# A change to a kernel

A Trainium2 kernel in Tile for eight cores. Each change is traced through the code before it is run; then its result is given, and at the end why.

## The inputs

From the reference program:

~~~python
kernel_name = 'mk_flamingo_gated_d1_seqx_r4_b3d528'
~~~

The reference program's inputs, by name, type and shape, before any split over the cores:

~~~text
x: bfloat16 [4, 512, 256]
ctx_1024: bfloat16 [4, 512, 256]
g_xattn: bfloat16 [1]
g_ffn: bfloat16 [1]
L0_xattn_W_kv: bfloat16 [256, 512]
L0_xattn_W_q: bfloat16 [256, 256]
L0_xattn_W_proj: bfloat16 [256, 256]
L0_xattn_b_proj: bfloat16 [256]
L0_ffn_gate_w: bfloat16 [8, 256]
L0_ffn_w_up: bfloat16 [8, 768, 256]
L0_ffn_w_down: bfloat16 [8, 256, 384]
L0_ffn_sg_gate: bfloat16 [384, 256]
L0_ffn_sg_up: bfloat16 [384, 256]
L0_ffn_sg_down: bfloat16 [256, 384]
~~~

## The kernel

This version passes the check below.

~~~python
import concourse.bass as bass
from concourse import bass_isa, mybir
from concourse.masks import make_identity
BF = mybir.dt.bfloat16
F32 = mybir.dt.float32
ALU = mybir.AluOpType
ACT = mybir.ActivationFunctionType
EPS = 1e-5
SUM_LO = 1e-25
SUM_HI = 1e30
CORES = ("core_a", "core_b", "hbm")
def input_shard_spec():
    return {
        "x": (("core_a", "core_b"), "hbm", None),
        "ctx_1024": (("core_a", "core_b"), None, None),
        "L0_ffn_w_up": (CORES, None, None),
        "L0_ffn_w_down": (CORES, None, None),
    }
def kernel(tc, ins, outs):
    with (
        tc.sbuf_pool(name="const", bufs=1) as cp,
        tc.sbuf_pool(name="work", bufs=2) as wp,
        tc.psum_pool(name="ps_s", bufs=2) as ps_s,
        tc.psum_pool(name="ps_acc", bufs=2) as ps_acc,
        tc.psum_pool(name="ps_w", bufs=2) as ps_w,
        tc.manual_schedule(engines={mybir.EngineType.PE, mybir.EngineType.Activation, mybir.EngineType.DVE, mybir.EngineType.Pool}),
    ):
        body(tc, ins, outs, cp, wp, ps_s, ps_acc, ps_w)
def body(tc, ins, outs, cp, wp, ps_s, ps_acc, ps_w):
    nc = tc.nc
    V, G, A, T, S = nc.vector, nc.gpsimd, nc.scalar, nc.tensor, nc.sync
    out = outs[0]
    n = 128
    def load(eng, shape, src, name):
        t = cp.tile(shape, BF, name=name)
        eng.dma_start(out=t[:], in_=src)
        return t
    x_src = ins["x"][0].rearrange("(t p) d -> p t d", p=128)
    ctx_src = ins["ctx_1024"][0].rearrange("(t p) d -> p t d", p=128)
    kv_src = ins["L0_xattn_W_kv"][:].rearrange("(t p) d -> p t d", p=128)
    x_sb = cp.tile([128, 2, 256], BF, name="x_sb")
    ctx_sb = cp.tile([128, 4, 256], BF, name="ctx_sb")
    wkv = cp.tile([128, 2, 512], BF, name="wkv")
    S.dma_start(out=x_sb[:, 0], in_=x_src[:, 0])
    A.dma_start(out=ctx_sb[:, 0:2], in_=ctx_src[:, 0:2])
    S.dma_start(out=wkv[:, :, 0:256], in_=kv_src[:, :, 0:256])
    A.dma_start(out=ctx_sb[:, 2:4], in_=ctx_src[:, 2:4])
    wq = load(S, [128, 2, 256], ins["L0_xattn_W_q"][:].rearrange("(t p) d -> p t d", p=128), "wq")
    S.dma_start(out=wkv[:, :, 256:512], in_=kv_src[:, :, 256:512])
    S.dma_start(out=x_sb[:, 1], in_=x_src[:, 1])
    up_e = load(S, [128, 6, 256], ins["L0_ffn_w_up"][0].rearrange("(t p) d -> p t d", p=128), "up_e")
    dn_e = load(S, [128, 2, 384], ins["L0_ffn_w_down"][0].rearrange("(t p) f -> p t f", p=128), "dn_e")
    gate_s = load(S, [128, 3, 256], ins["L0_ffn_sg_gate"][:].rearrange("(t p) d -> p t d", p=128), "gate_s")
    up_s = load(S, [128, 3, 256], ins["L0_ffn_sg_up"][:].rearrange("(t p) d -> p t d", p=128), "up_s")
    dn_s = load(S, [128, 2, 384], ins["L0_ffn_sg_down"][:].rearrange("(t p) f -> p t f", p=128), "dn_s")
    wp_sb = load(S, [128, 2, 256], ins["L0_xattn_W_proj"][:].rearrange("(t p) d -> p t d", p=128), "wp_sb")
    bp = load(S, [128, 256], ins["L0_xattn_b_proj"][:].partition_broadcast(128), "bp")
    xb = cp.tile([128, 2, 256], F32, name="xb")
    gw = cp.tile([128, 256], BF, name="gw")
    G.memset(gw[:], 0.0)
    S.dma_start(out=gw[0:8], in_=ins["L0_ffn_gate_w"][:])
    gg = cp.tile([128, 2], BF, name="gg")
    S.dma_start(out=gg[:, 0:1], in_=ins["g_xattn"][:].partition_broadcast(128))
    S.dma_start(out=gg[:, 1:2], in_=ins["g_ffn"][:].partition_broadcast(128))
    ident = cp.tile([128, 128], BF, name="ident")
    make_identity(nc, ident[:])
    nhalf = cp.tile([128, 2], F32, name="nhalf")
    G.memset(nhalf[:], -0.5)
    warm = cp.tile([128, 2], F32, name="warm")
    A.activation(out=warm[:], in_=nhalf[:], func=ACT.Exp)
    mask = cp.tile([128, 8], F32, name="mask")
    G.memset(mask[:], 1.0)
    G.affine_select(out=mask[:], in_=mask[:], compare_op=ALU.is_ge, fill=0.0, base=0, pattern=[[-16, 8]], channel_multiplier=1)
    G.affine_select(out=mask[:], in_=mask[:], compare_op=ALU.is_ge, fill=0.0, base=15, pattern=[[16, 8]], channel_multiplier=-1)
    maskb = cp.tile([128, 8], BF, name="maskb")
    G.tensor_copy(maskb[:], mask[:])
    zer = cp.tile([128, 512], BF, name="zer")
    V.memset(zer[:], 0.0)
    Vp = cp.tile([128, 4, 16, 32], BF, name="Vp")
    sf = cp.tile([128, 4, 512], F32, name="sf")
    pr = cp.tile([128, 4, 512], BF, name="pr")
    mx2 = cp.tile([128, 2, 512], F32, name="mx2")
    oT = cp.tile([128, 128], BF, name="oT")
    onesb = cp.tile([128, 128], BF, name="onesb")
    G.memset(onesb[:], 1.0)
    Va = cp.tile([128, 4, 16, 17], BF, name="Va")
    G.memset(Va[:, :, :, 16:17], 1.0)
    th = cp.tile([128, 2], F32, name="th")
    def rstd_of(mv, k):
        rs = wp.tile([128, 2], F32, name="rs")
        V.tensor_scalar(rs[:, 0:k], mv[:, 0:k, 1], EPS, None, ALU.add)
        G.tensor_tensor(rs[:, 0:k], rs[:, 0:k], nhalf[:, 0:k], ALU.pow)
        return rs
    xn = cp.tile([128, 2, 256], BF, name="xn")
    ln = {}
    def ln1a(t):
        st = wp.tile([128, 1, 6], F32, name="st")
        mv = wp.tile([128, 1, 2], F32, name="mv")
        V.bn_stats(st[:, 0], x_sb[:, t])
        V.bn_aggr(mv[:, 0], st[:, 0])
        ln[t] = mv, rstd_of(mv, 1)
    def ln1b(t):
        mv, rs1 = ln[t]
        V.tensor_scalar(xn[:, t], x_sb[:, t], mv[:, 0, 0:1], rs1[:, 0:1], ALU.subtract, ALU.mult)
    ctxT = cp.tile([128, 2, 512], BF, name="ctxT")
    def ctrans(kh):
        pt = ps_s.tile([128, 2, 2, 128], BF, name="pt", tag="s")
        for k in range(2):
            for c in range(2):
                T.transpose(pt[:, c, k], ctx_sb[:, 2 * kh + k, c * 128 : (c + 1) * 128], ident[:])
        A.copy(ctxT[:, :, kh * 256 : (kh + 1) * 256], pt[:].rearrange("p c k q -> p c (k q)"))
    xnT = cp.tile([128, 2, 256], BF, name="xnT")
    KT = cp.tile([128, 2, 512], BF, name="KT")
    QT = cp.tile([128, 2, 256], BF, name="QT")
    QTm = cp.tile([128, 2, 8, 256], BF, name="QTm")
    def kproj(g, lo, hi, eng):
        pk = ps_w.tile([128, 512], F32, name="pk", tag="w")
        for c in range(2):
            T.matmul(pk[:, lo:hi], lhsT=wkv[:, c, g * 128 : (g + 1) * 128], rhs=ctxT[:, c, lo:hi], start=c == 0, stop=c == 1)
        (A.copy if eng is A else V.tensor_copy)(KT[:, g, lo:hi], pk[:, lo:hi])
    def xtrans(t):
        pt = ps_w.tile([128, 2, 128], BF, name="pt", tag="w")
        for c in range(2):
            T.transpose(pt[:, c], xn[:, t, c * 128 : (c + 1) * 128], ident[:])
        V.tensor_copy(xnT[:, :, t * n : (t + 1) * n], pt[:])
    def qproj(g):
        pq = ps_acc.tile([128, n], F32, name="pq", tag="acc")
        for c in range(2):
            T.matmul(pq[:], lhsT=wq[:, c, g * 128 : (g + 1) * 128], rhs=xnT[:, c, 0:n], start=c == 0, stop=c == 1)
        return pq
    def qproj1():
        pq = ps_w.tile([128, 2, n], F32, name="pq1", tag="w")
        for g in range(2):
            for c in range(2):
                T.matmul(pq[:, g], lhsT=wq[:, c, g * 128 : (g + 1) * 128], rhs=xnT[:, c, n:], start=c == 0, stop=c == 1)
        V.tensor_copy(QT[:, :, n:], pq[:])
    def qmask(g, t, hq, eng, src=None):
        sl = slice(t * n, (t + 1) * n)
        src = QT[:, g, sl] if src is None else src[:]
        hs = slice(4 * hq, 4 * hq + 4)
        eng.tensor_tensor(QTm[:, g, hs, sl], src.unsqueeze(1).to_broadcast([128, 4, n]), maskb[:, hs].unsqueeze(2).to_broadcast([128, 4, n]), ALU.mult)
    def vproj(kk):
        pv = ps_w.tile([128, 2, 256], F32, name="pv", tag="w")
        for j in range(2):
            k = 2 * kk + j
            for c in range(2):
                T.matmul(pv[:, j], lhsT=ctxT[:, c, k * 128 : (k + 1) * 128], rhs=wkv[:, c, 256:512], start=c == 0, stop=c == 1)
        V.tensor_copy(Va[:, 2 * kk : 2 * kk + 2, :, 0:16], pv[:].rearrange("p j (h d) -> p j h d", d=16))
    pes = {}
    Os = [None, None]
    def sunit(ti, u, go=True):
        q, kh = divmod(u, 2)
        g, hq = divmod(q, 2)
        s = ps_s.tile([128, 2, 4, n], F32, name="s", tag="s")
        for j in range(2):
            k = 2 * kh + j
            T.matmul(s[:, j], lhsT=KT[:, g, k * 128 : (k + 1) * 128], rhs=QTm[:, g, 4 * hq : 4 * hq + 4, ti * n : (ti + 1) * n], start=True, stop=True)
        pes[ti, u] = s
        if go:
            eunit(ti, u)
    def eunit(ti, u):
        s = pes[ti, u]
        pe = wp.tile([128, 2, 4, n], BF, name="pe", bufs=8)
        A.activation(out=pe[:], in_=s[:], func=ACT.Exp, scale=0.25)
        pes[ti, u] = pe
    def pvunit(ti, q):
        if q == 0:
            Os[ti] = ps_acc.tile([128, 16, 17], F32, name="O", tag="acc")
        for hh in range(4):
            h = 4 * q + hh
            for k in range(4):
                T.matmul(Os[ti][:, h], lhsT=pes[ti, 2 * q + k // 2][:, k % 2, hh], rhs=Va[:, k, h], start=k == 0, stop=k == 3)
    mine = [cp.tile([128, 768], BF, name=f"mine{k}") for k in range(3)]
    wall = [cp.tile([128, 8, 768], BF, name=f"wall{k}") for k in range(3)]
    wsh = cp.tile([128, 3, 768], BF, name="wsh")
    ofin = [cp.tile([128, 256], BF, name=f"ofin{k}") for k in range(2)]
    oall = [cp.tile([128, 8, 256], BF, name=f"oall{k}") for k in range(2)]
    PIECES = [(0, 0, 128)] + [(1, lo, lo + 32) for lo in (0, 32, 64, 96)]
    gT = cp.tile([128, 2, 8], BF, name="gT")
    def wpiece(dst, gate, up, dn, ft, evac=True):
        pw = ps_w.tile([128, 6, 128], BF, name="pw", tag="w")
        for gu, src in ((0, gate), (1, up)):
            for c in range(2):
                T.transpose(pw[:, 2 * gu + c], src[:, ft, c * 128 : (c + 1) * 128], ident[:])
        for c in range(2):
            T.transpose(pw[:, 4 + c], dn[:, c, ft * 128 : (ft + 1) * 128], ident[:])
        if evac:
            V.tensor_copy(dst, pw[:].rearrange("p a b -> p (a b)"))
        return pw
    with tc.collective(
        replica_groups=[list(range(8))],
        shared_outs=[w[:] for w in wall] + [oall[k][lo:hi] for k, lo, hi in PIECES],
        sems=8,
    ) as cc:
        def own(ft):
            wpiece(mine[ft][:], up_e[:, 0:3], up_e[:, 3:6], dn_e, ft)
            inc = cc.remote_dma_broadcast_einops(wall[ft][:], mine[ft][:], remote_sem=cc.sems[ft], repeat="R p f -> S p R f")
            cc.wait_inc(cc.sems[ft], inc, acquire=[wall[ft][:]])
        def shared(ft, evac=True):
            return wpiece(wsh[:, ft], gate_s, up_s, dn_s, ft, evac)
        def shared_evac(ft, pw):
            V.tensor_copy(wsh[:, ft], pw[:].rearrange("p a b -> p (a b)"))
        def gates():
            pg = ps_w.tile([128, 2, 128], BF, name="pg", tag="w")
            for c in range(2):
                T.transpose(pg[:, c], gw[:, c * 128 : (c + 1) * 128], ident[:])
            V.tensor_copy(gT[:], pg[:, :, 0:8])
        x1s = [cp.tile([128, 256], F32, name=f"x1_{k}") for k in range(2)]
        xTs = [cp.tile([128, 2, n], BF, name=f"xT_{k}") for k in range(2)]
        xcs = [cp.tile([128, 8, 2, n], BF, name=f"xc_{k}") for k in range(2)]
        combs = [cp.tile([128, 8], BF, name=f"comb_{k}") for k in range(2)]
        tmp = {}
        def check(ti):
            sums = Os[ti][:, :, 16]
            cl = wp.tile([128, 16], F32, name="cl")
            V.tensor_scalar(cl[:], sums, SUM_LO, SUM_HI, ALU.max, ALU.min)
            bad = wp.tile([128, 16], BF, name="bad")
            V.tensor_tensor(bad[:], cl[:], sums, ALU.not_equal)
            tmp["bad", ti] = bad
        def flag(ti):
            pn = ps_w.tile([128, 16], F32, name="pn", tag="w")
            T.matmul(pn[:], lhsT=onesb[:], rhs=tmp["bad", ti][:], start=True, stop=True)
            fl = wp.tile([1, 1], mybir.dt.int32, name="fl")
            V.tensor_reduce(fl[:], pn[0:1, :], axis=mybir.AxisListType.X, op=ALU.max)
            tmp["fl", ti] = fl
        def guard(ti):
            reg = nc.values_load(tmp["fl", ti][0:1, 0:1], engines=[mybir.EngineType.PE, mybir.EngineType.Activation, mybir.EngineType.DVE, mybir.EngineType.Pool])
            with tc.If(reg != 0):
                exact(ti, tmp[ti])
        def exact(ti, On):
            ps = ps_w.tile([128, 512], F32, name="ps", tag="w")
            V.memset(Vp[:], 0.0)
            V.tensor_copy(Vp[:, :, :, 0:17], Va[:])
            for q in range(4):
                g, hq = divmod(q, 2)
                for k in range(4):
                    T.matmul(ps[:], lhsT=KT[:, g, k * 128 : (k + 1) * 128], rhs=QTm[:, g, 4 * hq : 4 * hq + 4, ti * n : (ti + 1) * n], start=True, stop=True)
                    V.tensor_copy(sf[:, k], ps[:])
                V.tensor_tensor(mx2[:], sf[:, 0:2], sf[:, 2:4], ALU.max)
                V.tensor_tensor(mx2[:, 0], mx2[:, 0], mx2[:, 1], ALU.max)
                G.partition_all_reduce(mx2[:, 1], mx2[:, 0], 128, bass_isa.ReduceOp.max)
                V.tensor_tensor(sf[:], sf[:], mx2[:, 1].unsqueeze(1).to_broadcast([128, 4, 512]), ALU.subtract)
                A.activation(out=sf[:], in_=sf[:], func=ACT.Tanh, scale=0.125)
                V.tensor_scalar(sf[:], sf[:], -1.0, 1.0, ALU.mult, ALU.add)
                V.reciprocal(sf[:], sf[:])
                V.tensor_scalar(pr[:], sf[:], 2.0, -1.0, ALU.mult, ALU.add)
                for k in range(4):
                    T.matmul(ps[:], lhsT=Vp[:, k, 4 * q : 4 * q + 4], rhs=pr[:, k], start=k == 0, stop=k == 3)
                for h in range(4):
                    V.tensor_copy(oT[32 * h : 32 * h + 32], ps[32 * h : 32 * h + 32, h * n : (h + 1) * n])
                pt = ps[:, 0:128].rearrange("p (h d) -> p h d", d=32)
                T.matmul(ps[:, 0:128], lhsT=oT[:], rhs=ident[:], start=True, stop=True)
                rx = wp.tile([128, 4, 1], F32, name="rx")
                V.reciprocal(rx[:], pt[:, :, 16:17])
                V.tensor_tensor(On[:, q * 64 : (q + 1) * 64].rearrange("p (h d) -> p h d", d=16), pt[:, :, 0:16], rx[:].to_broadcast([n, 4, 16]), ALU.mult)
        def mid1r(ti):
            rec = wp.tile([128, 16, 1], F32, name="rec")
            V.reciprocal(rec[:], Os[ti][:, :, 16:17])
            tmp[ti] = rec
        def mid1(ti):
            O = Os[ti]
            rec = tmp[ti]
            On = wp.tile([128, 256], BF, name="On")
            V.tensor_tensor(On[:].rearrange("p (h d) -> p h d", d=16), O[:, :, 0:16], rec[:].to_broadcast([n, 16, 16]), ALU.mult)
            tmp[ti] = On
        def copyT(ti, dst, src):
            (V.tensor_copy if ti == 0 else A.copy)(dst, src)
        def mid1b(ti):
            pt = ps_w.tile([128, 2, 128], BF, name="pt2", tag="w")
            for c in range(2):
                T.transpose(pt[:, c], tmp[ti][:, c * 128 : (c + 1) * 128], ident[:])
            OnT = wp.tile([128, 2, n], BF, name="OnT")
            copyT(ti, OnT[:], pt[:])
            tmp[ti] = OnT
        def mid2(ti):
            pp = ps_w.tile([128, 256], F32, name="pp", tag="w")
            for c in range(2):
                T.matmul(pp[:], lhsT=tmp[ti][:, c], rhs=wp_sb[:, c], start=c == 0, stop=c == 1)
            x1 = x1s[ti]
            V.scalar_tensor_tensor(x1[:], pp[:], th[:, 0:1], xb[:, ti], ALU.mult, ALU.add)
        def mid2s(ti):
            x1 = x1s[ti]
            st2 = wp.tile([128, 1, 6], F32, name="st2")
            mv2 = wp.tile([128, 1, 2], F32, name="mv2")
            V.bn_stats(st2[:, 0], x1[:])
            V.bn_aggr(mv2[:, 0], st2[:, 0])
            rs2 = rstd_of(mv2, 1)
            tmp[ti] = mv2, rs2
        def mid2b(ti):
            mv2, rs2 = tmp[ti]
            x1 = x1s[ti]
            xn2 = wp.tile([128, 256], BF, name="xn2")
            V.tensor_scalar(xn2[:], x1[:], mv2[:, 0, 0:1], rs2[:, 0:1], ALU.subtract, ALU.mult)
            tmp[ti] = xn2
        def mid3(ti):
            pt = ps_w.tile([128, 2, 128], BF, name="pt3", tag="w")
            for c in range(2):
                T.transpose(pt[:, c], tmp[ti][:, c * 128 : (c + 1) * 128], ident[:])
            V.tensor_copy(xTs[ti][:], pt[:])
        def mid4(ti):
            pl = ps_w.tile([128, 8], F32, name="pl", tag="w")
            for c in range(2):
                T.matmul(pl[:], lhsT=xTs[ti][:, c], rhs=gT[:, c], start=c == 0, stop=c == 1)
            m8 = wp.tile([128, 8], F32, name="m8")
            V.max(m8[:], pl[:])
            nb = wp.tile([128, 1], F32, name="nb")
            V.tensor_scalar(nb[:], m8[:, 0:1], m8[:, 1:2], -0.5, ALU.add, ALU.mult)
            sel = wp.tile([128, 8], F32, name="sel")
            V.tensor_scalar(sel[:], pl[:], m8[:, 1:2], 0.5, ALU.is_ge, ALU.mult)
            sg = wp.tile([128, 8], F32, name="sg")
            A.activation(out=sg[:], in_=pl[:], func=ACT.Tanh, bias=nb[:])
            tmp[ti] = sg, sel
        def mid4b(ti):
            sg, sel = tmp[ti]
            V.scalar_tensor_tensor(combs[ti][:], sg[:], 1.0, sel[:], ALU.add, ALU.mult)
        def mid5(ti, hf, mult=True):
            pc = ps_w.tile([128, 4, n], F32, name="pc", tag="w")
            for q in range(4):
                e = 4 * hf + q
                T.matmul(pc[:, q], lhsT=combs[ti][:, e : e + 1].to_broadcast([n, 128]), rhs=ident[:], start=True, stop=True)
            tmp["pc", ti, hf] = pc
            if not mult:
                return
            for k in range(2):
                mid5k(ti, hf, k)
        def mid5k(ti, hf, ep):
            pc = tmp["pc", ti, hf]
            V.tensor_tensor(
                xcs[ti][:, 4 * hf + 2 * ep : 4 * hf + 2 * ep + 2],
                pc[:, 2 * ep : 2 * ep + 2].unsqueeze(2).to_broadcast([128, 2, 2, n]),
                xTs[ti][:].unsqueeze(1).to_broadcast([128, 2, 2, n]),
                ALU.mult,
            )
        order = [(8, f) for f in range(3)] + [(e, f) for lo in (0, 4) for f in range(3) for e in range(lo, lo + 4)]
        Ys = [None, None]
        hhs = {}
        done = [0, 0]
        def W(e, f):
            return wsh[:, f] if e == 8 else wall[f][:, e]
        def gu_mm(ti, us, big):
            ug = g_mm(ti, us, big)
            u_mm(ti, ug)
            return ug
        def g_mm(ti, us, big=True):
            m = 4 if big else 2
            gu = (ps_s if big else ps_w).tile([128, 2, m, n], F32, name="gu", tag="s" if big else "w")
            for ui, (e, f) in enumerate(us):
                w = W(e, f)
                for k in range(2):
                    T.matmul(gu[:, 0, ui], lhsT=w[:, k * 128 : (k + 1) * 128], rhs=xTs[ti][:, k], start=k == 0, stop=k == 1)
            return us, gu
        def u_mm(ti, ug):
            us, gu = ug
            for ui, (e, f) in enumerate(us):
                w = W(e, f)
                for k in range(2):
                    r = xTs[ti][:, k] if e == 8 else xcs[ti][:, e, k]
                    T.matmul(gu[:, 1, ui], lhsT=w[:, 256 + k * 128 : 256 + (k + 1) * 128], rhs=r, start=k == 0, stop=k == 1)
        def silu(ug):
            us, gu = ug
            nu = len(us)
            h1 = wp.tile([128, 4, n], F32, name="h1", bufs=3)
            A.activation(out=h1[:, :nu], in_=gu[:, 0, :nu], func=ACT.Silu)
            return us, gu, h1
        def mul(ug):
            us, gu, h1 = ug
            nu = len(us)
            hh = wp.tile([128, 4, n], BF, name="hh", bufs=4)
            V.tensor_tensor(hh[:, :nu], h1[:, :nu], gu[:, 1, :nu], ALU.mult)
            return us, hh
        def silu_t(ug):
            us, gu = ug
            nu = len(us)
            tt = wp.tile([128, 4, n], F32, name="tt")
            A.activation(out=tt[:, :nu], in_=gu[:, 0, :nu], func=ACT.Tanh, scale=0.5)
            return us, gu, tt
        def mul_t(ug):
            us, gu, tt = ug
            nu = len(us)
            hh = wp.tile([128, 4, n], BF, name="hh", bufs=4)
            h1 = wp.tile([128, 4, n], F32, name="h1", bufs=3)
            V.scalar_tensor_tensor(h1[:, :nu], tt[:, :nu], 1.0, gu[:, 0, :nu], ALU.add, ALU.mult)
            V.scalar_tensor_tensor(hh[:, :nu], h1[:, :nu], 0.5, gu[:, 1, :nu], ALU.mult, ALU.mult)
            return us, hh
        def y_unit(ti, uh):
            us, hh = uh
            if Ys[ti] is None:
                Ys[ti] = ps_acc.tile([128, 256], F32, name="Y", tag="acc")
            for ui, (e, f) in enumerate(us):
                T.matmul(Ys[ti][:], lhsT=hh[:, ui], rhs=W(e, f)[:, 512:768], start=done[ti] == 0, stop=done[ti] == 26)
                done[ti] += 1
        def fin(ti):
            V.scalar_tensor_tensor(ofin[ti][:], Ys[ti][:], th[:, 1:2], x1s[ti][:], ALU.mult, ALU.add)
            dst = out.rearrange("b (h t) d -> t (b h) d", h=2)
            for j, (k, lo, hi) in enumerate(PIECES):
                if k == ti:
                    inc = cc.remote_dma_broadcast_einops(oall[k][lo:hi], ofin[k][lo:hi], remote_sem=cc.sems[3 + j], repeat="R p f -> S p R f")
                    cc.wait_inc(cc.sems[3 + j], inc, acquire=[oall[k][lo:hi]])
                    S.dma_start(out=dst[k * n + lo : k * n + hi], in_=oall[k][lo:hi])
        def spin(k):
            dm = ps_acc.tile([128, 512], F32, name="dm", tag="acc")
            for _ in range(k):
                T.matmul(dm[:], lhsT=zer[:, 0:128], rhs=zer[:], start=True, stop=True)
        spin(6)
        ln1a(0)
        ln1b(0)
        ctrans(0)
        ctrans(1)
        xtrans(0)
        kproj(0, 0, 256, A)
        pq = qproj(0)
        kproj(0, 256, 512, A)
        qmask(0, 0, 0, V, pq)
        pq1 = qproj(1)
        V.tensor_copy(QT[:, 1, 0:n], pq1[:])
        sunit(0, 0)
        qmask(0, 0, 1, V, pq)
        sunit(0, 1)
        ln1a(1)
        kproj(1, 0, 512, V)
        ln1b(1)
        qmask(1, 0, 0, G)
        qmask(1, 0, 1, G)
        sunit(0, 2)
        vproj(0)
        sunit(0, 3)
        vproj(1)
        xtrans(1)
        sunit(0, 4)
        sunit(0, 5)
        own(0)
        pvunit(0, 0)
        qproj1()
        sunit(0, 6)
        for g in range(2):
            for hq in range(2):
                qmask(g, 1, hq, V if g + hq == 0 else G)
        pvunit(0, 1)
        own(1)
        sunit(0, 7)
        A.activation(out=th[:], in_=gg[:], func=ACT.Tanh)
        for t in range(2):
            G.tensor_scalar(xb[:, t], bp[:], th[:, 0:1], None, ALU.mult)
            G.tensor_tensor(xb[:, t], xb[:, t], x_sb[:, t], ALU.add)
        gates()
        own(2)
        sunit(1, 0)
        pvunit(0, 2)
        sunit(1, 1)
        pvunit(0, 3)
        check(0)
        mid1r(0)
        sunit(1, 2)
        flag(0)
        mid1(0)
        p0 = shared(0, False)
        guard(0)
        mid1b(0)
        shared_evac(0, p0)
        sunit(1, 3)
        mid2(0)
        mid2s(0)
        pvunit(1, 0)
        sunit(1, 4)
        shared(1)
        sunit(1, 5)
        pvunit(1, 1)
        sunit(1, 6)
        mid2b(0)
        mid3(0)
        p2 = shared(2, False)
        mid4(0)
        shared_evac(2, p2)
        sunit(1, 7)
        pvunit(1, 2)
        mid4b(0)
        u0 = g_mm(0, order[0:3])
        mid5(0, 0)
        u_mm(0, u0)
        u0 = silu(u0)
        groups = [order[i : i + 4] for i in range(3, 27, 4)]
        g = g_mm(0, groups[0])
        pvunit(1, 3)
        u_mm(0, g)
        g = silu(g)
        u0 = mul(u0)
        h0 = mul(g)
        mid5(0, 1, False)
        g1 = silu(gu_mm(0, groups[1], True))
        y_unit(0, u0)
        check(1)
        mid1r(1)
        flag(1)
        mid1(1)
        y_unit(0, h0)
        g2 = silu(gu_mm(0, groups[2], True))
        guard(1)
        mid1b(1)
        h1 = mul(g1)
        mid5k(0, 1, 0)
        mid5k(0, 1, 1)
        y_unit(0, h1)
        g3 = silu(gu_mm(0, groups[3], True))
        h2 = mul(g2)
        mid2(1)
        h3 = mul(g3)
        mid2s(1)
        y_unit(0, h2)
        g4 = silu(gu_mm(0, groups[4], True))
        y_unit(0, h3)
        h4 = mul(g4)
        mid2b(1)
        g5 = silu(gu_mm(0, groups[5], True))
        mid3(1)
        y_unit(0, h4)
        mid4(1)
        groups = [order[0:3]] + [order[i : i + 4] for i in range(3, 23, 4)]
        a = silu(gu_mm(1, groups[0], True))
        mid4b(1)
        prev = mul(g5)
        mid5(1, 0)
        b = g_mm(1, groups[1])
        y_unit(0, prev)
        u_mm(1, b)
        b = silu(b)
        a = mul(a)
        fin(0)
        b = mul(b)
        c = g_mm(1, groups[2])
        y_unit(1, a)
        u_mm(1, c)
        c = mul(silu(c))
        mid5(1, 1, False)
        mid5k(1, 1, 0)
        mid5k(1, 1, 1)
        y_unit(1, b)
        d = gu_mm(1, groups[3], True)
        d = mul(silu(d))
        y_unit(1, c)
        prev = d
        for us in groups[4:]:
            cur = mul(silu(gu_mm(1, us, True)))
            y_unit(1, prev)
            prev = cur
        e0 = mul(silu(gu_mm(1, order[23:25], False)))
        e1 = mul(silu(gu_mm(1, order[25:27], False)))
        y_unit(1, prev)
        y_unit(1, e0)
        y_unit(1, e1)
        fin(1)
~~~

## The check

Each version is built for the chip and then run in the instruction-level simulator with its race detector on. The run must end, and the outputs must be finite and agree with the reference within bounds. A version can fail by a data race, a semaphore race, a deadlock, NaN or inf, wrong values, a read of memory that it has not written, or a refusal by the build. The simulator fills memory that was never written with NaN and refuses most reads of bytes that still belong to an earlier tile. Tile gives a tile its slot at its first write; tiles of one tag take their slots in the order in which the code first writes them, while other ready work may be reordered; a deadlock over slots is found when the kernel is built.

## Change 1, to the kernel above

~~~diff
--- before.py
+++ after.py
@@ -86,6 +86,7 @@
     Va = cp.tile([128, 4, 16, 17], BF, name="Va")
     G.memset(Va[:, :, :, 16:17], 1.0)
     th = cp.tile([128, 2], F32, name="th")
+    hth = cp.tile([128, 1], F32, name="hth")
     def rstd_of(mv, k):
         rs = wp.tile([128, 2], F32, name="rs")
         V.tensor_scalar(rs[:, 0:k], mv[:, 0:k, 1], EPS, None, ALU.add)
@@ -207,8 +208,8 @@
             V.tensor_copy(gT[:], pg[:, :, 0:8])
         x1s = [cp.tile([128, 256], F32, name=f"x1_{k}") for k in range(2)]
         xTs = [cp.tile([128, 2, n], BF, name=f"xT_{k}") for k in range(2)]
-        xcs = [cp.tile([128, 8, 2, n], BF, name=f"xc_{k}") for k in range(2)]
-        combs = [cp.tile([128, 8], BF, name=f"comb_{k}") for k in range(2)]
+        accs = [cp.tile([128, 256], F32, name=f"acc_{k}") for k in range(2)]
+        combs = [cp.tile([128, 8], F32, name=f"comb_{k}") for k in range(2)]
         tmp = {}
         def check(ti):
             sums = Os[ti][:, :, 16]
@@ -306,35 +307,16 @@
             nb = wp.tile([128, 1], F32, name="nb")
             V.tensor_scalar(nb[:], m8[:, 0:1], m8[:, 1:2], -0.5, ALU.add, ALU.mult)
             sel = wp.tile([128, 8], F32, name="sel")
-            V.tensor_scalar(sel[:], pl[:], m8[:, 1:2], 0.5, ALU.is_ge, ALU.mult)
+            V.tensor_scalar(sel[:], pl[:], m8[:, 1:2], hth[:], ALU.is_ge, ALU.mult)
             sg = wp.tile([128, 8], F32, name="sg")
             A.activation(out=sg[:], in_=pl[:], func=ACT.Tanh, bias=nb[:])
             tmp[ti] = sg, sel
         def mid4b(ti):
             sg, sel = tmp[ti]
             V.scalar_tensor_tensor(combs[ti][:], sg[:], 1.0, sel[:], ALU.add, ALU.mult)
-        def mid5(ti, hf, mult=True):
-            pc = ps_w.tile([128, 4, n], F32, name="pc", tag="w")
-            for q in range(4):
-                e = 4 * hf + q
-                T.matmul(pc[:, q], lhsT=combs[ti][:, e : e + 1].to_broadcast([n, 128]), rhs=ident[:], start=True, stop=True)
-            tmp["pc", ti, hf] = pc
-            if not mult:
-                return
-            for k in range(2):
-                mid5k(ti, hf, k)
-        def mid5k(ti, hf, ep):
-            pc = tmp["pc", ti, hf]
-            V.tensor_tensor(
-                xcs[ti][:, 4 * hf + 2 * ep : 4 * hf + 2 * ep + 2],
-                pc[:, 2 * ep : 2 * ep + 2].unsqueeze(2).to_broadcast([128, 2, 2, n]),
-                xTs[ti][:].unsqueeze(1).to_broadcast([128, 2, 2, n]),
-                ALU.mult,
-            )
-        order = [(8, f) for f in range(3)] + [(e, f) for lo in (0, 4) for f in range(3) for e in range(lo, lo + 4)]
-        Ys = [None, None]
-        hhs = {}
-        done = [0, 0]
+        order = [(8, f) for f in range(3)] + [(e, f) for e in range(8) for f in range(3)]
+        Ys = {}
+        pend = []
         def W(e, f):
             return wsh[:, f] if e == 8 else wall[f][:, e]
         def gu_mm(ti, us, big):
@@ -354,7 +336,7 @@
             for ui, (e, f) in enumerate(us):
                 w = W(e, f)
                 for k in range(2):
-                    r = xTs[ti][:, k] if e == 8 else xcs[ti][:, e, k]
+                    r = xTs[ti][:, k]
                     T.matmul(gu[:, 1, ui], lhsT=w[:, 256 + k * 128 : 256 + (k + 1) * 128], rhs=r, start=k == 0, stop=k == 1)
         def silu(ug):
             us, gu = ug
@@ -384,13 +366,19 @@
             return us, hh
         def y_unit(ti, uh):
             us, hh = uh
-            if Ys[ti] is None:
-                Ys[ti] = ps_acc.tile([128, 256], F32, name="Y", tag="acc")
             for ui, (e, f) in enumerate(us):
-                T.matmul(Ys[ti][:], lhsT=hh[:, ui], rhs=W(e, f)[:, 512:768], start=done[ti] == 0, stop=done[ti] == 26)
-                done[ti] += 1
+                if f == 0:
+                    Ys[ti, e] = ps_acc.tile([128, 256], F32, name="Y", tag="acc")
+                T.matmul(Ys[ti, e][:], lhsT=hh[:, ui], rhs=W(e, f)[:, 512:768], start=f == 0, stop=f == 2)
+                if f == 2:
+                    pend.append((ti, e))
+        def flush():
+            while pend:
+                ti, e = pend.pop(0)
+                base, w = (x1s[ti], th[:, 1:2]) if e == 8 else (accs[ti], combs[ti][:, e : e + 1])
+                dst = ofin[ti] if e == 7 else accs[ti]
+                V.scalar_tensor_tensor(dst[:], Ys[ti, e][:], w, base[:], ALU.mult, ALU.add)
         def fin(ti):
-            V.scalar_tensor_tensor(ofin[ti][:], Ys[ti][:], th[:, 1:2], x1s[ti][:], ALU.mult, ALU.add)
             dst = out.rearrange("b (h t) d -> t (b h) d", h=2)
             for j, (k, lo, hi) in enumerate(PIECES):
                 if k == ti:
@@ -439,6 +427,7 @@
         own(1)
         sunit(0, 7)
         A.activation(out=th[:], in_=gg[:], func=ACT.Tanh)
+        G.tensor_scalar(hth[:], th[:, 1:2], 0.5, None, ALU.mult)
         for t in range(2):
             G.tensor_scalar(xb[:, t], bp[:], th[:, 0:1], None, ALU.mult)
             G.tensor_tensor(xb[:, t], xb[:, t], x_sb[:, t], ALU.add)
@@ -474,77 +463,61 @@
         sunit(1, 7)
         pvunit(1, 2)
         mid4b(0)
-        u0 = g_mm(0, order[0:3])
-        mid5(0, 0)
-        u_mm(0, u0)
-        u0 = silu(u0)
+        u0 = silu_t(gu_mm(0, order[0:3], True))
         groups = [order[i : i + 4] for i in range(3, 27, 4)]
-        g = g_mm(0, groups[0])
         pvunit(1, 3)
-        u_mm(0, g)
-        g = silu(g)
-        u0 = mul(u0)
-        h0 = mul(g)
-        mid5(0, 1, False)
-        g1 = silu(gu_mm(0, groups[1], True))
-        y_unit(0, u0)
+        g0 = silu(gu_mm(0, groups[0], True))
+        u0 = mul_t(u0)
         check(1)
         mid1r(1)
+        mid1(1)
+        g1 = silu(gu_mm(0, groups[1], True))
         flag(1)
-        mid1(1)
+        y_unit(0, u0)
+        h0 = mul(g0)
         y_unit(0, h0)
         g2 = silu(gu_mm(0, groups[2], True))
         guard(1)
         mid1b(1)
+        flush()
         h1 = mul(g1)
-        mid5k(0, 1, 0)
-        mid5k(0, 1, 1)
         y_unit(0, h1)
         g3 = silu(gu_mm(0, groups[3], True))
         h2 = mul(g2)
+        flush()
         mid2(1)
+        y_unit(0, h2)
         h3 = mul(g3)
         mid2s(1)
-        y_unit(0, h2)
+        flush()
         g4 = silu(gu_mm(0, groups[4], True))
         y_unit(0, h3)
         h4 = mul(g4)
+        flush()
         mid2b(1)
         g5 = silu(gu_mm(0, groups[5], True))
         mid3(1)
         y_unit(0, h4)
         mid4(1)
-        groups = [order[0:3]] + [order[i : i + 4] for i in range(3, 23, 4)]
-        a = silu(gu_mm(1, groups[0], True))
+        h5 = mul(g5)
+        flush()
+        a = silu(gu_mm(1, order[0:3], True))
         mid4b(1)
-        prev = mul(g5)
-        mid5(1, 0)
-        b = g_mm(1, groups[1])
-        y_unit(0, prev)
-        u_mm(1, b)
-        b = silu(b)
-        a = mul(a)
+        y_unit(0, h5)
+        prev = mul(a)
+        flush()
         fin(0)
-        b = mul(b)
-        c = g_mm(1, groups[2])
-        y_unit(1, a)
-        u_mm(1, c)
-        c = mul(silu(c))
-        mid5(1, 1, False)
-        mid5k(1, 1, 0)
-        mid5k(1, 1, 1)
-        y_unit(1, b)
-        d = gu_mm(1, groups[3], True)
-        d = mul(silu(d))
-        y_unit(1, c)
-        prev = d
-        for us in groups[4:]:
+        for us in groups[:5]:
             cur = mul(silu(gu_mm(1, us, True)))
+            flush()
             y_unit(1, prev)
             prev = cur
         e0 = mul(silu(gu_mm(1, order[23:25], False)))
+        flush()
         e1 = mul(silu(gu_mm(1, order[25:27], False)))
         y_unit(1, prev)
         y_unit(1, e0)
+        flush()
         y_unit(1, e1)
+        flush()
         fin(1)
~~~

### Trace

1. Hunks in order.
 - `hth` is a new [128,1] F32 const tile.
 - `xcs` (2 × 4 KiB per partition) goes. `accs` (2 × 1 KiB) arrives, and `combs` becomes F32.
 - `sel` now uses `hth[:]` in place of 0.5.
 - `mid5` and `mid5k` go, and `order` becomes expert-major.
 - `u_mm` always streams `xTs`.
 - `y_unit` opens one `ps_acc` tile per (ti, e) under tag "acc". `flush` drains finished ones on V into `accs` or `ofin`. `fin` only sends.
 - `hth` is written on Pool after `th`.
 - The tail schedule is rewritten: `silu_t`/`mul_t` for the first unit, and `flush()` calls between units.

2. Is `hth` written before it is read? `G.tensor_scalar(hth[:], th[:, 1:2], 0.5, None, ALU.mult)` follows the Tanh that writes `th`, and `mid4(0)` comes much later in the code. In `sel` the two pointer scalars are `m8[:, 1:2]` and `hth[:]`, both F32; the Trainium skill's VectorE page requires two such scalars to share a dtype, and they do.

3. Does the arithmetic still give the same sum? `combs` = (tanh + 1)·is_ge·0.5·th1, so it is the routing weight times `th[:,1]`. For e = 8, acc = Y8·th1 + x1. For e = 0..6, acc += Y_e·comb_e. For e = 7 the result goes to `ofin`. In `order`, e = 8 comes first and e = 7 last, so `accs` is written at e = 8 before any read. The in-place `accs` update uses identical APs. Each `scalar_tensor_tensor` has one PSUM tensor (`Ys`) and one SBUF tensor. `silu_t` and `mul_t` give (tanh(g/2)+1)·g·0.5·up, which is silu(g)·up. The values hold.

4. SBUF: "tt" is newly used (2 × 2 KiB) and `accs` adds 2 KiB, while 8 KiB of `xcs` goes. The total shrinks. "h1" with 3 slots: g0 takes the first, `mul_t` the second, g1 the third. g2 needs one of them back, and `mul_t` and `mul(g0)` read theirs earlier in the code. That reuse is sound.

5. PSUM tag "s", two slots of two banks: u0 and g0 hold them, and g1 needs u0's slot. `mul_t(u0)` on V needs only `silu_t(u0)` and u0's matmuls, both earlier. PE can go on to g1.

6. Tag "acc" has `bufs=2`. Its tiles in code order are dm, pq, pq1, O(0), O(1), then Y(0,8), Y(0,0), Y(0,1) and so on. The old code had one Y per row tile. Now each expert takes a slot and keeps it until its `flush` line on V reads it.

7. First unit: `y_unit(0, u0)` runs (8,0), (8,1), (8,2). Y(0,8) takes O(0)'s slot, free since `mid1(0)`. After f == 2, `pend` = [(0,8)]. No `flush()` follows yet.

8. Second unit: `y_unit(0, h0)` with groups[0] = order[3:7] = (0,0), (0,1), (0,2), (1,0). Y(0,0) needs O(1)'s slot. O(1) is last read by `mid1(1)`, which is now before `h0 = mul(g0)` on V, so that slot is free. At (1,0) a third tile, Y(0,1), is first written while Y(0,8) and Y(0,0) occupy both slots. The PE matmul must wait for the `flush` read of Y(0,8).

9. Can V reach that read? The code after `y_unit(0, h0)` is `g2 = silu(gu_mm(0, groups[2], True))`, `guard(1)`, `mid1b(1)`, `flush()`. `tc.manual_schedule` names PE, Activation, DVE and Pool, so those engines follow code order. Before `flush`, V has `flag(1)`'s reduce and `mul(g0)`, both satisfied by earlier PE work, and then the conditional of `guard(1)`.

10. What does the conditional contain? `with tc.If(reg != 0): exact(ti, tmp[ti])` holds PE matmuls and V copies: `T.matmul(ps[:], ...)` followed by `V.tensor_copy(sf[:, k], ps[:])`. `values_load` names all four engines. Work inside an If is one unit that cannot be mixed with work outside it. So:
 - PE's part of the If comes after the (1,0) matmul in PE order.
 - V's part waits on PE's part inside the block.
 - The `flush` read of Y(0,8) comes after the If in V order.
 - The (1,0) matmul waits for that read to release the slot.

 The cycle closes: matmul (1,0) → flush of (0,8) → the If unit → matmul (1,0). Slots are assigned when the kernel is built, so whether the branch would be taken at run time is no escape. Nor can `flush` move ahead of the If, because it lies across the block boundary and V is in manual order.

11. Do other waits on "acc" close?
 - The first `flush` covers (0,8) and (0,0), so h1's (2,0) would find Y(0,0)'s slot.
 - h2's (3,0) needs Y(0,1), and the `flush` after `h2 = mul(g2)` has it pending.
 - h3 needs Y(0,2) and Y(0,3), flushed after `mid2s(1)`.
 - h4 and h5 have a flush just before, or on V without need of later PE work.
 - In row tile 1, groups[0] finds (1,8) flushed in the same trip.
 - At the end, e0's (7,0) needs Y(1,5), flushed only after `y_unit(1, e0)` in the code. V's work before that flush is e1's `mul`, whose matmuls precede it on PE, and no If intervenes. That wait is met.

 Only the place in step 8 has a conditional between the waiting write and its release.

12. `fin(0)` follows the flush of (0,6) and (0,7), so `ofin[0]` is complete before the broadcast. The eight semaphores are used as before: 0..2 for weights and 3..7 for PIECES. No change there.

13. Weighing: values, operands and space hold. The one fault is the third live "acc" tile at (1,0), whose release on V stands behind `guard(1)`'s If, which in turn stands behind the waiting PE matmul. It lies on every schedule that respects manual order, and should be met while slots are assigned. How the builder treats the boundary of an If under manual order is not in the printed lines, which leaves a small chance. The forecast is a deadlock reported at build.

Verdict before the run: it deadlocks (chance of passing: 9 in 100).

### Result

The version deadlocked.

~~~text
concourse.bass_interp.DeadlockException: Deadlock detected!
Tile Y_809 (needed by I-810, InstMatmult from kernel.py::372) is waiting for a slot of tag 'acc' of pool 'ps_acc' (bufs=2); all of that tag's slots are held by Y_799, Y_805.
If the tiles on a line above must be live at the same time, raise bufs= for their tag or give some of them another tag.
Core 0, ins I-812, InstMatmult from kernel.py::332 deadlocked waiting for instruction I-810, InstMatmult from kernel.py::372 to start in instruction I-812
Core 0, ins I-813, InstMatmult from kernel.py::332 deadlocked waiting for instruction I-812, InstMatmult from kernel.py::332 to start in instruction I-813
Core 0, ins I-814, InstMatmult from kernel.py::332 deadlocked waiting for instruction I-813, InstMatmult from kernel.py::332 to start in instruction I-814
Core 0, ins I-817, InstMatmult from kernel.py::332 deadlocked waiting for instruction I-815, InstMatmult from kernels/tile_own_3
~~~

## Trying a fix

Steps 8 to 10 found it: I-810 at line 372 is the (1,0) matmul, its Y_809 waits behind Y_799 for (0,8) and Y_805 for (0,0). The release must precede `guard(1)`. The late flush around `y_unit(1, e0)` is moved up too. The last line is cut.

~~~diff
--- before.py
+++ after.py
@@ -475,4 +475,5 @@
         flag(1)
         y_unit(0, u0)
+        flush()
         h0 = mul(g0)
         y_unit(0, h0)
@@ -517,4 +518,5 @@
         e1 = mul(silu(gu_mm(1, order[25:27], False)))
         y_unit(1, prev)
+        flush()
         y_unit(1, e0)
         flush()
~~~

V now reads Y(0,8) before `mul(g0)` and before the If, needing only the three matmuls of `y_unit(0, u0)`, so (1,0) gets that slot. Every later third "acc" tile then has its flush earlier in the code, (7,0) of row tile 1 included. The sums keep their order and no tile is added. The remaining risk is a fault that the failed build hid, in the `hth` scalar or the expert sums; it looks small. Chance of passing: 87 in 100.

The patched version passed the check.

The run confirms that the two flushes together pass the check; the patched version was not run on a chip, and neither flush was tested alone. The patch cures the fault and keeps one Y per expert. It fixes the flush of Y(0,8) ahead of `mul(g0)` on VectorE. "moved up" is wrong: a `flush()` is added and the later one stays. "needing only the three matmuls" is wrong: that flush also reads `th` and `x1s[0]`, both written earlier.

## Why change 1 failed

The deciding rule is that a slot of a two-slot tag is held until the last reader of its tile, and that under `tc.manual_schedule` work in an If is one unit that work outside on the listed engines cannot cross. The slot half comes from the check's terms and the message; the If half is read from the code and from how Tile schedules an If, since the visible message does not name the block. Before the change each row tile had one Y, so no third accumulator was opened ahead of `guard(1)`.

On a chip. The build stops while the instructions are being ordered, so no program exists and nothing reaches a chip.

The trace in hindsight. Steps 8 to 10 decided it and hold. The message confirms tag, slot count and holders.

Recounted: groups[0] is (0,0), (0,1), (0,2), (1,0); SBUF loses 8 KiB and gains 2 KiB of `accs` and 4 KiB of "tt"; the later waits in step 11 have their flush before them, except e0's (7,0), which needs the slot of Y(1,5).

Whether that late wait is met without a flush before it, as step 11 holds, stays open (not run): the patched version adds a `flush()` there, and the failing build stopped earlier. The result agrees with step 10's treatment of the If under manual order but does not isolate it: no version was run with the late flush and without the If between.

To carry over. When one accumulator is split into several tiles of a two-slot PSUM tag, list the first write of each third tile and check that the read freeing its slot comes earlier in code order, or at least waits for nothing that stands behind that write. Where `tc.manual_schedule` orders both engines, a conditional block between the two that holds work of both engines makes such a wait.
